# A change to a kernel

A Trainium2 kernel in raw Bass. Each change is traced through the code before it is run; then its result is given, and at the end why.

## The inputs

From the reference program:

~~~python
kernel_name = 'mk_adj_seq_d1_adj_r2_39fcec'
_drawn_inputs = setup_inputs
def setup_inputs(seed: int=0):
    np.random.seed(seed)
    _w = jnp.asarray
    def _rec_inputs():
        import jax
        import jax.numpy as jnp
        _gk = jax.random.key(seed)
        x = 0.0003765 + 1 * jax.random.normal(jax.random.fold_in(_gk, 1), (64, 128, 256), jnp.float32)
        _w = (1.0 + jnp.arange(128, dtype=jnp.float32)) ** (-0.5)
        _w = _w / _w.mean()
        _pij = jnp.clip(0.0625 * _w[:, None] * _w[None, :], 0.0, 1.0)
        _a = jax.random.uniform(jax.random.fold_in(_gk, 2), (64, 128, 128)) < _pij
        adj = _a.astype(jnp.int32)
        return (x, adj)
    x, adj = _rec_inputs()
    def _L0_gnn_setup():
        import jax, jax.numpy as jnp
        import numpy as np
        B, N, H, D = (8, 512, 256, 4)
        EPS = 1e-08
        LN_EPS = 1e-05
        def _linear(x, W, b):
            return x @ W.T + b
        key = jax.random.key(seed)
        ks = jax.random.split(key, 20)
        inp = {'adj': jax.random.randint(ks[0], (B, N, N), 0, D + 1, dtype=jnp.int32), 'relative_pos': jax.random.randint(ks[1], (B, N, N), 0, 16, dtype=jnp.int32), 'hid': jax.random.normal(ks[2], (B, N, H), dtype=jnp.float32), 'Wd': jax.random.normal(ks[3], (H, D * H), dtype=jnp.float32) * (1.0 / np.sqrt(D * H)), 'bd': jnp.zeros((H,), jnp.float32)}
        s = 1.0 / np.sqrt(H)
        for i, nm in enumerate(['ri', 'rh', 'zi', 'zh', 'ni', 'nh']):
            inp['W' + nm] = jax.random.normal(ks[4 + i], (H, H), dtype=jnp.float32) * s
            inp['b' + nm] = jnp.zeros((H,), jnp.float32)
        inp['gamma'] = jnp.ones((H,), jnp.float32)
        inp['beta'] = jnp.zeros((H,), jnp.float32)
        return inp
    _L0_gnn_all = _L0_gnn_setup()
    _L0_gnn_in = {k: v for k, v in _L0_gnn_all.items() if k in ('Wd', 'bd', 'Wri', 'bri', 'Wrh', 'brh', 'Wzi', 'bzi', 'Wzh', 'bzh', 'Wni', 'bni', 'Wnh', 'bnh', 'gamma', 'beta')}
    del _L0_gnn_all
    return {'x': x, 'adj': adj, 'L0_gnn_Wd': _L0_gnn_in['Wd'], 'L0_gnn_bd': _L0_gnn_in['bd'], 'L0_gnn_Wri': _L0_gnn_in['Wri'], 'L0_gnn_bri': _L0_gnn_in['bri'], 'L0_gnn_Wrh': _L0_gnn_in['Wrh'], 'L0_gnn_brh': _L0_gnn_in['brh'], 'L0_gnn_Wzi': _L0_gnn_in['Wzi'], 'L0_gnn_bzi': _L0_gnn_in['bzi'], 'L0_gnn_Wzh': _L0_gnn_in['Wzh'], 'L0_gnn_bzh': _L0_gnn_in['bzh'], 'L0_gnn_Wni': _L0_gnn_in['Wni'], 'L0_gnn_bni': _L0_gnn_in['bni'], 'L0_gnn_Wnh': _L0_gnn_in['Wnh'], 'L0_gnn_bnh': _L0_gnn_in['bnh'], 'L0_gnn_gamma': _L0_gnn_in['gamma'], 'L0_gnn_beta': _L0_gnn_in['beta']}
def setup_inputs(seed=0):
    import zlib
    import numpy as np
    out = dict(_drawn_inputs(seed))
    spreads = {'L0_gnn_bd': (0.0, 0.1),
     'L0_gnn_bri': (0.0, 0.66),
     'L0_gnn_brh': (0.0, 0.615),
     'L0_gnn_bzi': (0.0, 0.1),
     'L0_gnn_bzh': (0.0, 0.1),
     'L0_gnn_bni': (0.0, 0.1),
     'L0_gnn_bnh': (0.0, 0.1),
     'L0_gnn_gamma': (1.0, 0.2),
     'L0_gnn_beta': (0.0, 0.1)}
    factors = {'L0_gnn_Wri': 2.797}
    for name, (base, spread) in spreads.items():
        noise = np.random.default_rng([zlib.crc32(name.encode()), seed]).standard_normal(out[name].shape)
        drawn = base * np.exp(spread * noise) if base else spread * noise
        out[name] = jnp.asarray(drawn.astype(out[name].dtype))
    for name, factor in factors.items():
        out[name] = (out[name] * factor).astype(out[name].dtype)
    return out
~~~

## The kernel

This version passes the check below. Parts that the changes do not touch are left out, as marked.

~~~python
import concourse.bass as bass
from concourse import mybir
from contextlib import ExitStack
GRAPHS, N, H, D = 64, 128, 256, 4
EPS, LN_EPS = 1e-8, 1e-5
HC = H // 128
PAIRS = GRAPHS // 2
LAG_GATES = 2
LAG_MIX = LAG_GATES + 1
LAG_NORM = LAG_MIX + 1
STEPS = PAIRS + LAG_NORM
XRING = 4
BODY = XRING
FIRST = 6
ROUNDS = 6
LAST = FIRST + ROUNDS * BODY
GATE = 3 * 128
A21, A22, A11, A12, S1, S3, S2, S4 = range(8)
# ... lines 19 to 24 stand in the diff
    ctx = ExitStack()
    with ctx:
        def sb(name, shape, dt=f32):
            return ctx.enter_context(nc.sbuf_tensor(name, shape, dt))
        def bank(name):
            return ctx.enter_context(nc.psum_tensor(name, [128, 512], f32))
        def sem(name):
            return ctx.enter_context(nc.semaphore(name))
        wd_hi = sb("wd_hi", [128, HC, D * H], f32r)
        wd_lo = sb("wd_lo", [128, HC, D * H], f32r)
        wx_hi = sb("wx_hi", [128, WBLOCKS, GATE], f32r)
        wx_lo = sb("wx_lo", [128, WBLOCKS, GATE], f32r)
        wo_hi = sb("wo_hi", [128, WBLOCKS, GATE], f32r)
        wo_lo = sb("wo_lo", [128, WBLOCKS, GATE], f32r)
# ... lines 39 to 41 left out
        bd_rows = sb("bd_rows", [128, H])
        vec_rows = sb("vec_rows", [128, 4 * H])
        gamma_rows, beta_rows = slice(2 * H, 3 * H), slice(3 * H, 4 * H)
# ... lines 45 to 48 left out
        x_f = sb("x_f", [128, 2, 8, N])
        x_hi = sb("x_hi", [128, XRING, 8, N], f32r)
        x_lo = sb("x_lo", [128, XRING, 8, N], f32r)
        adj_in = sb("adj_in", [128, 2, 2 * N], i32)
        x_rows = sb("x_rows", [128, 2, 2, H])
        masks = sb("masks", [128, 2, 2, D, N], f32r)
        y_hi = sb("y_hi", [128, 2, D * H], f32r)
        y_lo = sb("y_lo", [128, 2, D * H], f32r)
        counts = sb("counts", [128, 2, 2, D])
        rcount = sb("rcount", [128, 2, 2, D])
        ratio = sb("ratio", [128, 2, 2, 2])
        out_rows = sb("out_rows", [128, 2, H])
        o_sums = sb("o_sums", [128, 5, N])
        o_hi = sb("o_hi", [128, 2, 7, N], f32r)
        o_lo = sb("o_lo", [128, 2, 7, N], f32r)
        stats = sb("stats", [128, 2, 6])
        mean_var = sb("mean_var", [128, 2, 2])
        var_eps = sb("var_eps", [128, 2])
        rstd = sb("rstd", [128, 2])
        shared = sb("shared", [128, 8 * H + 2 * 8 * GATE])
        wd_f = shared[:, 0:8 * H].rearrange("p (c f) -> p c f", c=HC)
        wx_f = shared[:, 8 * H:8 * H + 8 * GATE].rearrange("p (b f) -> p b f", b=8)
        wo_f = shared[:, 8 * H + 8 * GATE:8 * H + 16 * GATE].rearrange("p (b f) -> p b f", b=8)
        def later(at, parts):
            return shared[:, at:at + parts * 512]
# ... lines 74 to 80 stand in the diff
        z_part = later(5632, 1)
        u3_sb = later(7168, 1)
        normed = later(6144, 2).rearrange("p (k g f) -> p k g f", k=2, g=2)
        more_vec = x_rows[:, :, :, :].rearrange("p k g f -> p (k g f)")
        y_bank = [bank("y_bank0"), bank("y_bank1")]
        p_bank = bank("p_bank")
        alpha = bank("alpha")
        beta = bank("beta")
        gamma = bank("gamma")
        t_bank = bank("t_bank")
        mix = bank("mix")
        x_loaded = [sem("x_loaded0"), sem("x_loaded1")]
        adj0_loaded = sem("adj0_loaded")
        adj_loaded = [sem("adj_loaded0"), sem("adj_loaded1")]
        rows_loaded = [sem("rows_loaded0"), sem("rows_loaded1")]
        wd_loaded = [sem(f"wd_loaded{t}") for t in range(2 * HC)]
        wx_loaded = sem("wx_loaded")
        wo_loaded = sem("wo_loaded")
# ... lines 99 to 104 left out
        banks_marked = sem("banks_marked")
        wd_hi_ready = sem("wd_hi_ready")
        wd_ready = sem("wd_ready")
        wx_sum = sem("wx_sum")
        wo_sum = sem("wo_sum")
# ... lines 110 to 125 stand in the diff
        rcount_ready = sem("rcount_ready")
        ratio_ready = sem("ratio_ready")
        y_done = [sem("y0_done"), sem("y1_done")]
        yhi_ready = [sem("yhi0_ready"), sem("yhi1_ready")]
        ylo_ready = [sem("ylo0_ready"), sem("ylo1_ready")]
        p_first = sem("p_first")
        p_scaled = sem("p_scaled")
        p_done = sem("p_done")
        half_ready = sem("half_ready")
# ... lines 135 to 149 left out
        p7_done = sem("p7_done")
        p4_done = sem("p4_done")
        p3_done = sem("p3_done")
        u2_ready = sem("u2_ready")
        u3_ready = sem("u3_ready")
# ... lines 155 to 160 left out
        pre_ready = sem("pre_ready")
# ... lines 162 to 166 left out
        mv_ready = sem("mv_ready")
        ve_ready = sem("ve_ready")
        rstd_ready = sem("rstd_ready")
        scaled_ready = sem("scaled_ready")
        result_ready = sem("result_ready")
# ... lines 172 to 179 left out
        def has_pair(k):
            return 0 <= k < PAIRS
        def half(b):
            return slice(b * 512, (b + 1) * 512)
        def split_lo(dst, full, hi):
            return dst, full, hi.bitcast(f32), ALU.subtract
        def label_masks(k, d):
            src = adj_in[:, k % 2, :].rearrange("p (g m) -> p g m", g=2)
            return masks[:, k % 2, :, d, :], src, float(d + 1), None, ALU.is_equal
# ... lines 189 to 192 left out
        def _(sp):
            def load_x(k, index):
                sp.dma_start(x_f[:, k % 2, 0:4, :], xT[index].rearrange("p (b n) -> p b n", b=4))\
                    .then_inc(x_loaded[k % 2], 16)
            def load_adj(k, index):
                sp.dma_start(adj_in[:, k % 2, :], adjT[index]).then_inc(adj_loaded[k % 2], 16)
            load_x(0, 0)
            load_wd(sp, 0, 0)
            load_wd(sp, 1, 0)
            load_wd(sp, 1, 1)
            sp.dma_start(bd_rows[:, :], bd.partition_broadcast(128)).then_inc(bd_loaded, 16)
            load_x(1, 1)
            for part, dst, signal in ((0, wx_f, wx_loaded), (1, wo_f, wo_loaded)):
                src = wgT[part].rearrange("p (b f) -> p b f", b=4)
                sp.dma_start(dst[:, 0:PLAIN, :], src[:, 0:PLAIN, :]).then_inc(signal, 16)
                sp.dma_start(dst[:, B12, :], src[:, PLAIN, :]).then_inc(signal, 16)
            load_adj(1, 1)
            sp.dma_start(vec_rows[:, :], vectors[0:4 * H].partition_broadcast(128)).then_inc(vec_loaded, 16)
# ... lines 211 to 217 stand in the diff
                k = i - LAG_GATES
                if has_pair(k):
                    if k == 0:
                        sp.wait_ge(bias_ready, 1)
                    if k >= 2:
                        sp.wait_ge(from_ready, up(k - 1))
                    sp.dma_start(x_rows[:, k % 2, :, :], x[up(k)].rearrange("p (g f) -> p g f", g=2))\
                        .then_inc(rows_loaded[k % 2], 16)
                j = i - LAG_NORM
                if has_pair(j):
                    sp.wait_ge(result_ready, up(2 * j + 2, 2))
                    sp.dma_start(out[up(j)].rearrange("p (g f) -> p g f", g=2), normed[:, j % 2, :, :])\
                        .then_inc(stored[j % 2], 16)
            run_steps(sp, step)
            for slot in range(2):
                sp.wait_ge(stored[slot], 16 * PAIRS // 2)
        @block.tensor
        def _(pe):
# ... lines 236 to 245 left out
            def step(i, up):
                q = i - LAG_GATES
                def y(g, b):
                    if not has_pair(i):
                        return
                    if b == 0 and g == 0:
                        if i == 0:
                            pe.wait_ge(xlo0_ready, 1)
                        else:
                            pe.wait_ge(xlo_ready, up(i))
                    if 2 * i + g >= 1:
                        pe.wait_ge(ylo_ready[b], up(2 * i + g, 2))
                    for c in range(HC):
# ... lines 259 to 261 left out
                        done = three_passes(y_bank[b][:, :], x_hi[:, i % XRING, blk, :], x_lo[:, i % XRING, blk, :],
# ... lines 263 to 265 left out
                def count(k):
                    pe.wait_ge(masks_ready, up(D * (k + 1), D))
                    if k >= 2:
                        pe.wait_ge(olo_ready, up(k - 1))
                    elif k == 1:
                        pe.wait_ge(counts_ready, 1)
                    for g in range(2):
                        halves = masks[:, k % 2, g, :, :].bitcast(bf16).rearrange("n d (m t) -> n d m t", t=2)
                        for d in range(D):
                            last = nc.tensor.matmul(t_bank[:, g * D + d:g * D + d + 1], halves[:, d, :, 1],
                                                    ones_bf[:, :], start=True, stop=True)
                    last.then_inc(count_done, 1)
                def p_part(k, g, second):
                    at = 2 * k + g
                    if second:
                        pe.wait_ge(p_scaled, up(2 * at + 2, 4))
                    else:
                        pe.wait_ge(ylo_ready[0], up(at + 1, 2))
                        pe.wait_ge(ylo_ready[1], up(at + 1, 2))
                        if at >= 1:
                            pe.wait_ge(out_ready, up(at, 2))
                    for b in range(2):
                        d = 2 * b + second
                        for part in (y_hi, y_lo):
                            first = not second and b == 0 and part is y_hi
                            last = nc.tensor.matmul(p_bank[:, b * H:(b + 1) * H], masks[:, k % 2, g, d, :],
                                                    part[:, g, d * H:(d + 1) * H], start=first,
                                                    stop=(part is y_lo),
                                                    skip_group_check=second or b == 1)
# ... lines 295 to 306 stand in the diff
                        pe.wait_ge(oslo_ready, up(q + 1))
                    return three_passes(dst[:, 128:512], o_hi[:, q % 2, left - 1, :], o_lo[:, q % 2, left - 1, :],
# ... lines 309 to 322 stand in the diff
                if has_pair(i - 1):
                    pe.wait_ge(out_ready, up(2 * i, 2))
                    if i < PAIRS:
                        pe.wait_ge(counts_ready, up(i + 1))
                    for g in range(2):
                        for c in range(HC):
                            last = nc.tensor.transpose(t_bank[:, (2 * g + c) * N:(2 * g + c + 1) * N],
                                                       out_rows[:, g, c * N:(c + 1) * N], ident[:, :])
                    last.then_inc(t_done, 1)
                if has_pair(q):
                    pe.wait_ge(beta_seeded, up(q + 1))
                    product(alpha, S2, T2).then_inc(p6_done, 1)
                    product(beta, A12, B21).then_inc(p2_done, 1)
# ... lines 336 to 340 left out
                if has_pair(q):
                    pe.wait_ge(u2_ready, up(q + 1))
                    product(alpha, S3, T3).then_inc(p7_done, 1)
# ... lines 344 to 346 left out
                if has_pair(q):
                    pe.wait_ge(u3_ready, up(q + 1))
                    product(alpha, A22, T4).then_inc(p4_done, 1)
                    pe.wait_ge(c22_ready, up(q + 1))
                    product(gamma, S4, B22).then_inc(p3_done, 1)
                if has_pair(i):
                    p_part(i, 1, False)
                if has_pair(i + 1):
                    count(i + 1)
# ... lines 356 to 377 stand in the diff
                        nc.scalar.activation(y_hi[:, g, half(b)], y_bank[b][:, :], ACT.Copy)\
                            .then_inc(yhi_ready[b], 1)
                def scale(k, g):
                    act.wait_ge(p_first, up(2 * k + g + 1, 2))
                    act.wait_ge(ratio_ready, up(k + 1))
                    for b in range(2):
                        nc.scalar.activation(p_bank[:, b * H:(b + 1) * H], p_bank[:, b * H:(b + 1) * H], ACT.Copy,
                                             scale=ratio[:, k % 2, g, b:b + 1]).then_inc(p_scaled, 1)
                if has_pair(i - 1):
                    scale(i - 1, 1)
                if has_pair(q):
                    if q >= 1:
                        act.wait_ge(c12_ready, up(q))
                    else:
                        act.wait_ge(bias_ready, 1)
                        act.wait_ge(banks_marked, 1)
# ... lines 394 to 401 stand in the diff
                        act.wait_ge(c11_ready, up(q))
                    nc.scalar.activation(beta[:, :], alpha[:, :], ACT.Copy).then_inc(beta_seeded, 1)
                if has_pair(m):
                    act.wait_ge(c11_ready, up(m + 1))
                    act.wait_ge(c21_ready, up(m + 1))
                    act.wait_ge(c22_ready, up(m + 1))
                    act.wait_ge(c12_ready, up(m + 1))
                    if m >= 1:
                        act.wait_ge(zpart_ready, up(m))
# ... lines 411 to 417 stand in the diff
                    if m >= 1:
# ... lines 419 to 426 stand in the diff
                        act.wait_ge(p3_done, up(i - 2))
                    nc.scalar.activation(o_hi[:, (i - 1) % 2, 0:3, :],
                                         t_bank[:, N:4 * N].rearrange("p (b n) -> p b n", b=3), ACT.Relu)\
                        .then_inc(ohi_ready, 1)
                    if i >= 2:
                        act.wait_ge(osum_ready, up(4 * (i - 1), 4))
                    nc.scalar.activation(o_sums[:, A21, :], t_bank[:, 0:N], ACT.Relu).then_inc(relu_ready, 1)
                    nc.scalar.activation(t_bank[:, N:4 * N], t_bank[:, N:4 * N], ACT.Relu).then_inc(relu_ready, 1)
                if has_pair(q):
# ... lines 436 to 438 left out
                    nc.scalar.activation(u2_sb[:, :], alpha[:, :], ACT.Copy).then_inc(u2_ready, 1)
                    act.wait_ge(p2_done, up(q + 1))
                    if q >= 1:
                        act.wait_ge(pre_ready, up(q))
                        act.wait_ge(rz_ready, up(q))
                    nc.scalar.activation(c_sb[:, 1, 0, :], beta[:, :], ACT.Copy).then_inc(c11_ready, 1)
                if has_pair(i):
                    scale(i, 0)
                y_high(1, 0)
                if has_pair(q):
                    act.wait_ge(p7_done, up(q + 1))
# ... lines 450 to 475 stand in the diff
                        act.wait_ge(pre_ready, up(q))
                        act.wait_ge(rz_ready, up(q))
                    nc.scalar.activation(c_sb[:, 0, 0, :], alpha[:, :], ACT.Copy).then_inc(c21_ready, 1)
                if has_pair(i - 1):
# ... lines 480 to 484 left out
                    nc.scalar.activation(alpha[:, :], vec_rows[:, 0:512], ACT.Copy).then_inc(alpha_loaded, 1)
            run_steps(act, step)
        @block.vector
        def _(dve):
            dve.wait_ge(xhi_ready, 1)
            nc.vector.tensor_tensor(*split_lo(x_lo[:, 0, 0:4, :], x_f[:, 0, 0:4, :], x_hi[:, 0, 0:4, :]))\
                .then_inc(xlo0_ready, 1)
            for b in range(2):
                for c in range(HC):
                    dve.wait_ge(wd_hi_ready, b * HC + c + 1)
                    nc.vector.tensor_tensor(*split_lo(wd_lo[:, c, half(b)], wd_f[:, c, half(b)],
                                                      wd_hi[:, c, half(b)])).then_inc(wd_ready, 1)
            dve.wait_ge(adj0_loaded, 16)
            for d in range(D):
                nc.vector.tensor_scalar(*label_masks(0, d)).then_inc(masks_ready, 1)
            def step(i, up):
                q, m, j = i - LAG_GATES, i - LAG_MIX, i - LAG_NORM
                def y_low(g, b):
                    if has_pair(i):
                        dve.wait_ge(yhi_ready[b], up(2 * i + g + 1, 2))
                        nc.vector.tensor_tensor(*split_lo(y_lo[:, g, half(b)], y_bank[b][:, :], y_hi[:, g, half(b)]))\
                            .then_inc(ylo_ready[b], 1)
                def sum_labels(k, g):
                    dve.wait_ge(p_done, up(2 * k + g + 1, 2))
                    if k >= 1:
                        dve.wait_ge(t_done, up(k))
                    nc.vector.scalar_tensor_tensor(out_rows[:, g, :], p_bank[:, 0:H], rcount[:, k % 2, g, 1:2],
                                                   bd_rows[:, :], ALU.mult, ALU.add).then_inc(half_ready, 1)
# ... lines 513 to 530 stand in the diff
                        dve.wait_ge(mv_ready, up(2 * m, 2))
                    nc.vector.bn_stats(stats[:, g, :], mix[:, g * H:(g + 1) * H]).then_inc(stats_ready[g], 1)
                def norm_sums(g):
# ... lines 534 to 545 stand in the diff
                    for g in range(2):
                        dve.wait_ge(scaled_ready, up(2 * j + g + 1, 2))
                        nc.vector.scalar_tensor_tensor(normed[:, j % 2, g, :], mix[:, g * H:(g + 1) * H],
                                                       rstd[:, g:g + 1], vec_rows[:, beta_rows],
                                                       ALU.mult, ALU.add).then_inc(result_ready, 1)
# ... lines 551 to 566 stand in the diff
                    dve.wait_ge(rn_ready, up(m + 1))
# ... lines 568 to 582 stand in the diff
                    if i >= 2:
                        dve.wait_ge(oslo_ready, up(i - 1))
                    nc.vector.tensor_tensor(o_sums[:, S1 - 3, :], o_sums[:, A21, :], blocks[:, A22, :], ALU.add)\
                        .then_inc(osum_ready, 1)
                    nc.vector.tensor_tensor(o_sums[:, S3 - 3, :], o_sums[:, A21, :], blocks[:, A11, :], ALU.subtract)\
                        .then_inc(osum_ready, 1)
                    dve.wait_ge(osum_ready, up(4 * i - 2, 4))
                    nc.vector.tensor_tensor(o_sums[:, S2 - 3, :], o_sums[:, S1 - 3, :], blocks[:, A11, :],
                                            ALU.subtract).then_inc(osum_ready, 1)
                    dve.wait_ge(ohi_ready, up(i))
                    nc.vector.tensor_tensor(*split_lo(o_lo[:, (i - 1) % 2, 0:3, :], blocks[:, 1:4, :],
                                                      o_hi[:, (i - 1) % 2, 0:3, :])).then_inc(olo_ready, 1)
# ... lines 595 to 612 stand in the diff
                    if q >= 1:
                        dve.wait_ge(pre_ready, up(q))
                        dve.wait_ge(rz_ready, up(q))
                    nc.vector.tensor_tensor(c_sb[:, 0, 1, :], gamma[:, :], u3_sb[:, :], ALU.add).then_inc(c22_ready, 1)
# ... lines 617 to 625 left out
                if i == 0:
                    dve.wait_ge(wx_loaded, 32)
                    nc.vector.tensor_tensor(wx_f[:, T1, :], wx_f[:, B12, :], wx_f[:, B11, :], ALU.subtract)\
                        .then_inc(wx_sum, 1)
                    nc.vector.tensor_tensor(wx_f[:, T3, :], wx_f[:, B12, :], wx_f[:, B22, :], ALU.subtract)\
                        .then_inc(wx_sum, 1)
                    dve.wait_ge(wx_sum, 2)
                    nc.vector.tensor_tensor(wx_f[:, T2, :], wx_f[:, B22, :], wx_f[:, T1, :], ALU.subtract)\
                        .then_inc(wx_sum, 1)
# ... lines 635 to 640 stand in the diff
                        .then_inc(bias_part, 1)
                    nc.vector.tensor_tensor(more_vec[:, 128:GATE], more_vec[:, 128:GATE], more_vec[:, 768:1024],
                                            ALU.add).then_inc(bias_part, 1)
# ... lines 644 to 652 stand in the diff
                    if q >= 1:
# ... lines 654 to 661 stand in the diff
            nc.gpsimd.memset(zeros_bf[:, :], 0.0).then_inc(zeros_ready, 1)
            nc.gpsimd.memset(power[:, :], -0.5).then_inc(ident_zero, 1)
            nc.gpsimd.memset(ident[:, :], 0.0).then_inc(ident_zero, 1)
            load_wd(pool, 0, 1)
            pool.dma_start(adj_in[:, 0, :], adjT[0]).then_inc(adj0_loaded, 16)
            nc.gpsimd.memset(ones_bf[:, :], 1.0)
            nc.gpsimd.memset(ln_eps[:, :], LN_EPS)
# ... lines 669 to 699 stand in the diff
                    if m >= 1:
                        pool.wait_ge(zpart_ready, up(m))
                    nc.gpsimd.tensor_tensor(from_n[:, :], x_rows[:, m % 2, :, :].rearrange("p g f -> p (g f)"), n_sb[:, :],
                                            ALU.subtract).then_inc(from_ready, 1)
                    pool.wait_ge(from_ready, up(m + 1))
                    if m >= 1:
                        pool.wait_ge(mix_ready, up(m))
# ... lines 707 to 718 stand in the diff
                        .then_inc(wo_sum, 1)
                    nc.gpsimd.tensor_tensor(wo_f[:, T3, :], wo_f[:, B12, :], wo_f[:, B22, :], ALU.subtract)\
                        .then_inc(wo_sum, 1)
                    pool.wait_ge(wo_sum, 2)
                    nc.gpsimd.tensor_tensor(wo_f[:, T2, :], wo_f[:, B22, :], wo_f[:, T1, :], ALU.subtract)\
                        .then_inc(wo_sum, 1)
# ... lines 725 to 735 stand in the diff
                        pool.wait_ge(p3_done, up(i - 2))
                    nc.gpsimd.tensor_tensor(*split_lo(o_lo[:, (i - 1) % 2, 3:7, :], o_sums[:, 1:5, :],
                                                      o_hi[:, (i - 1) % 2, 3:7, :])).then_inc(oslo_ready, 1)
                if has_pair(m):
                    pool.wait_ge(mv_ready, up(2 * m + 2, 2))
                    nc.gpsimd.tensor_tensor(var_eps[:, :], mean_var[:, :, 1], ln_eps[:, :], ALU.add)\
                        .then_inc(ve_ready, 1)
                    if m >= 1:
                        pool.wait_ge(result_ready, up(2 * m, 2))
# ... lines 745 to 747 left out
def kernel(x, adj, L0_gnn_Wd, L0_gnn_bd, L0_gnn_Wri, L0_gnn_bri, L0_gnn_Wrh, L0_gnn_brh, L0_gnn_Wzi, L0_gnn_bzi,
# ... lines 749 to 760 left out
    xT = np.asarray(x).reshape(PAIRS, 2, N, HC, 128).transpose(0, 4, 1, 3, 2).reshape(PAIRS, 128, 2 * HC * N)
    adjT = np.asarray(adj).reshape(PAIRS, 2, N, N).transpose(0, 3, 1, 2).reshape(PAIRS, N, 2 * N)
    rows = np.asarray(x).reshape(PAIRS, 2, N, H).transpose(0, 2, 1, 3).reshape(PAIRS, N, 2 * H)
    wd = np.asarray(L0_gnn_Wd).reshape(H, D, H).transpose(1, 0, 2).reshape(D * H, H)
# ... lines 765 to 779 left out
    args.append(nc.dram_tensor("out", (PAIRS, N, 2 * H), mybir.dt.float32, kind="ExternalOutput").ap())
    gnn_kernel(nc, *args)
    res = run_bass_kernel_spmd(nc, [{f"in_{n}": a for n, a in arrays.items()}], core_ids=[0])
    return res.results[0]["out"].reshape(PAIRS, N, 2, H).transpose(0, 2, 1, 3).reshape(GRAPHS, N, H)
~~~

## The check

Each version is built for the chip and then run in the instruction-level simulator with its race detector on. The run must end, and the outputs must be finite and agree with the reference within bounds. A version can fail by a data race, a semaphore race, a deadlock, NaN or inf, wrong values, a read of memory that it has not written, or a refusal by the build. The simulator fills memory that was never written with NaN and refuses most reads of bytes that still belong to an earlier tile.

## Change 1, to the kernel above

~~~diff
--- before.py
+++ after.py
@@ -19,6 +19,7 @@
 B11, B21, B22, T1, T2, T3, T4, B12 = range(8)
 WBLOCKS = 7
 PLAIN = 3
+ASKED = (B11, T1, T2, B21, T3, T4, B22)
 def gnn_kernel(nc, x, xT, adjT, wdT, wgT, bd, vectors, out):
     f32, f32r, bf16, i32 = mybir.dt.float32, mybir.dt.float32r, mybir.dt.bfloat16, mybir.dt.int32
     ALU, ACT = mybir.AluOpType, mybir.ActivationFunctionType
@@ -74,7 +75,6 @@
         c_sb = later(0, 4).rearrange("p (g j f) -> p g j f", g=2, j=2)
         rz_sb = later(2048, 2).rearrange("p (g j f) -> p g j f", g=2, j=2)
         u2_sb = later(3072, 1)
-        rn_sb = later(3584, 1)
         pre_n = later(4096, 1)
         n_sb = later(4608, 1)
         from_n = later(5120, 1)
@@ -110,16 +110,15 @@
         wx_hi_ready = sem("wx_hi_ready")
         wo_hi_ready = sem("wo_hi_ready")
         wx_ready = sem("wx_ready")
-        wo_plain_ready = sem("wo_plain_ready")
-        wo_sums_ready = sem("wo_sums_ready")
+        wo_ready = sem("wo_ready")
         bias_part = sem("bias_part")
         bias_ready = sem("bias_ready")
         xhi_ready = sem("xhi_ready")
         xlo0_ready = sem("xlo0_ready")
         xlo_ready = sem("xlo_ready")
         xsum_ready = sem("xsum_ready")
-        xshi_ready = sem("xshi_ready")
-        xslo_ready = sem("xslo_ready")
+        xshi0_ready = sem("xshi0_ready")
+        xslo0_ready = sem("xslo0_ready")
         masks_ready = sem("masks_ready")
         count_done = sem("count_done")
         counts_ready = sem("counts_ready")
@@ -211,7 +210,11 @@
             sp.dma_start(more_vec[:, :], vectors[4 * H:8 * H].partition_broadcast(128)).then_inc(vec_loaded, 16)
             def step(i, up):
                 if has_pair(i + 2):
-                    sp.wait_ge(xsum_ready, up(3 * i + 3, 3))
+                    if i == 0:
+                        sp.wait_ge(xlo0_ready, 1)
+                        sp.wait_ge(xslo0_ready, 1)
+                    else:
+                        sp.wait_ge(xlo_ready, up(i))
                     load_x(i, up(i + 2))
                     sp.wait_ge(masks_ready, up(D * (i + 1), D))
                     load_adj(i, up(i + 2))
@@ -295,12 +298,12 @@
                     last.then_inc(p_done if second else p_first, 1)
                 def product(dst, left, w):
                     slot = q % XRING
+                    if q == 0:
+                        pe.wait_ge(wx_ready, ASKED.index(w) + 1)
                     three_passes(dst[:, 0:GATE], x_hi[:, slot, left, :], x_lo[:, slot, left, :],
                                  wx_hi[:, w, :], wx_lo[:, w, :])
-                    if q == 0 and w <= B22:
-                        pe.wait_ge(wo_plain_ready, 1)
-                    elif q == 0:
-                        pe.wait_ge(wo_sums_ready, w - B22)
+                    if q == 0:
+                        pe.wait_ge(wo_ready, ASKED.index(w) + 1)
                     if w <= B22 and left != S4:
                         pe.wait_ge(olo_ready, up(q + 1))
                     else:
@@ -309,14 +312,13 @@
                                         wo_hi[:, w, :], wo_lo[:, w, :])
                 y(0, 0)
                 if has_pair(q):
-                    if q == 0:
-                        pe.wait_ge(wx_ready, 2)
                     pe.wait_ge(alpha_loaded, up(q + 1))
                     product(alpha, A11, B11).then_inc(p1_done, 1)
                 if has_pair(i - 1):
                     p_part(i - 1, 1, True)
                 if has_pair(q):
-                    pe.wait_ge(xslo_ready, up(q + 1))
+                    if q == 0:
+                        pe.wait_ge(xslo0_ready, 1)
                     pe.wait_ge(gamma_loaded, up(q + 1))
                     product(gamma, S1, T1).then_inc(p5_done, 1)
                 y(0, 1)
@@ -356,22 +358,31 @@
             run_steps(pe, step)
         @block.scalar
         def _(act):
-            def split_plain(k, slot_free, loaded):
-                act.wait_ge(x_loaded[k % 2], loaded)
-                if slot_free is not None:
-                    act.wait_ge(p3_done, slot_free)
-                nc.scalar.activation(x_hi[:, k % XRING, 0:4, :], x_f[:, k % 2, 0:4, :], ACT.Copy)\
-                    .then_inc(xhi_ready, 1)
             act.wait_ge(ident_zero, 1)
             nc.scalar.activation(warm[:, :], power[:, 0:1], ACT.Sigmoid)
-            split_plain(0, None, 16)
+            act.wait_ge(x_loaded[0], 16)
+            nc.scalar.activation(x_hi[:, 0, 0:4, :], x_f[:, 0, 0:4, :], ACT.Copy).then_inc(xhi_ready, 1)
             for b in range(2):
                 for c in range(HC):
                     act.wait_ge(wd_loaded[b * HC + c], 16)
                     nc.scalar.activation(wd_hi[:, c, half(b)], wd_f[:, c, half(b)], ACT.Copy)\
                         .then_inc(wd_hi_ready, 1)
+            act.wait_ge(xsum_ready, 3)
+            nc.scalar.activation(x_hi[:, 0, 4:8, :], x_f[:, 0, 4:8, :], ACT.Copy).then_inc(xshi0_ready, 1)
             def step(i, up):
                 q, m = i - LAG_GATES, i - LAG_MIX
+                def weights_x(w):
+                    if w <= B22:
+                        act.wait_ge(wx_loaded, 32)
+                    else:
+                        act.wait_ge(wx_sum, 4)
+                    nc.scalar.activation(wx_hi[:, w, :], wx_f[:, w, :], ACT.Copy).then_inc(wx_hi_ready, 1)
+                def weights_o(w):
+                    if w <= B22:
+                        act.wait_ge(wo_loaded, 32)
+                    else:
+                        act.wait_ge(wo_sum, 4)
+                    nc.scalar.activation(wo_hi[:, w, :], wo_f[:, w, :], ACT.Copy).then_inc(wo_hi_ready, 1)
                 def y_high(g, b):
                     if has_pair(i):
                         act.wait_ge(y_done[b], up(2 * i + g + 1, 2))
@@ -394,8 +405,11 @@
                     nc.scalar.activation(gamma[:, :], bias_step[:, :], ACT.Copy).then_inc(gamma_loaded, 1)
                 y_high(0, 0)
                 if i == 1:
-                    act.wait_ge(wx_sum, 4)
-                    nc.scalar.activation(wx_hi[:, T1:B12, :], wx_f[:, T1:B12, :], ACT.Copy).then_inc(wx_hi_ready, 1)
+                    weights_x(T2)
+                    weights_o(B11)
+                if i == 2:
+                    weights_x(B22)
+                    weights_o(T3)
                 if has_pair(q):
                     act.wait_ge(p1_done, up(q + 1))
                     if q >= 1:
@@ -411,7 +425,11 @@
                         act.wait_ge(rn_ready, up(m))
                     nc.scalar.activation(rz_sb[:, :, :, :], c_sb[:, :, :, 128:GATE], ACT.Sigmoid).then_inc(rz_ready, 1)
                 if has_pair(i + 1):
-                    split_plain(i + 1, up(i - 2) if i >= 3 else None, up(16 * ((i + 1) // 2 + 1), 8))
+                    k = i + 1
+                    act.wait_ge(xsum_ready, up(3 * k + 3, 3))
+                    if k >= XRING:
+                        act.wait_ge(p3_done, up(i - 2))
+                    nc.scalar.activation(x_hi[:, k % XRING, :, :], x_f[:, k % 2, :, :], ACT.Copy).then_inc(xhi_ready, 1)
                 y_high(0, 1)
                 if has_pair(m):
                     act.wait_ge(pre_ready, up(m + 1))
@@ -419,8 +437,10 @@
                         act.wait_ge(mix_ready, up(m))
                     nc.scalar.activation(n_sb[:, :], pre_n[:, :], ACT.Tanh).then_inc(tanh_ready, 1)
                 if i == 1:
-                    act.wait_ge(wo_loaded, 32)
-                    nc.scalar.activation(wo_hi[:, 0:PLAIN, :], wo_f[:, 0:PLAIN, :], ACT.Copy).then_inc(wo_hi_ready, 1)
+                    weights_o(T1)
+                    weights_x(B21)
+                if i == 2:
+                    weights_o(T4)
                 if has_pair(i - 1):
                     act.wait_ge(t_done, up(i))
                     if i >= 4:
@@ -450,26 +470,25 @@
                     if q >= 1:
                         act.wait_ge(c22_ready, up(q))
                     nc.scalar.activation(u3_sb[:, :], alpha[:, :], ACT.Copy).then_inc(u3_ready, 1)
-                if i == 1:
-                    act.wait_ge(wo_sum, 4)
-                    nc.scalar.activation(wo_hi[:, T1:B12, :], wo_f[:, T1:B12, :], ACT.Copy).then_inc(wo_hi_ready, 1)
+                if i == 0:
+                    weights_x(B11)
+                if i == 1:
+                    weights_x(T3)
+                    weights_o(T2)
+                if i == 2:
+                    weights_o(B22)
                 if has_pair(i - 1):
                     act.wait_ge(osum_ready, up(4 * i, 4))
                     if i >= 4:
                         act.wait_ge(p3_done, up(i - 2))
                     nc.scalar.activation(o_hi[:, (i - 1) % 2, 3:7, :], o_sums[:, 1:5, :], ACT.Copy)\
                         .then_inc(oshi_ready, 1)
-                for k in (0, 1) if i == 0 else (i + 1,):
-                    if has_pair(k):
-                        act.wait_ge(xsum_ready, up(3 * k + 3, 3))
-                        if k >= XRING:
-                            act.wait_ge(p3_done, up(i - 2))
-                        nc.scalar.activation(x_hi[:, k % XRING, 4:8, :], x_f[:, k % 2, 4:8, :], ACT.Copy)\
-                            .then_inc(xshi_ready, 1)
                 y_high(1, 1)
                 if i == 0:
-                    act.wait_ge(wx_loaded, 32)
-                    nc.scalar.activation(wx_hi[:, 0:PLAIN, :], wx_f[:, 0:PLAIN, :], ACT.Copy).then_inc(wx_hi_ready, 1)
+                    weights_x(T1)
+                if i == 1:
+                    weights_o(B21)
+                    weights_x(T4)
                 if has_pair(q):
                     act.wait_ge(p4_done, up(q + 1))
                     if q >= 1:
@@ -513,18 +532,21 @@
                     dve.wait_ge(half_ready, up(2 * k + g + 1, 2))
                     nc.vector.scalar_tensor_tensor(out_rows[:, g, :], p_bank[:, H:2 * H], rcount[:, k % 2, g, 3:4],
                                                    out_rows[:, g, :], ALU.mult, ALU.add).then_inc(out_ready, 1)
-                def invert_counts(k):
+                def count_add(k):
                     dve.wait_ge(count_done, up(k + 1))
                     if k >= 2:
+                        dve.wait_ge(half_ready, up(2 * k - 2, 2))
+                    nc.vector.tensor_scalar(counts[:, k % 2, :, :], t_bank[:, 0:2 * D].rearrange("p (g d) -> p g d", g=2),
+                                            EPS, None, ALU.add).then_inc(counts_ready, 1)
+                def count_invert(k):
+                    dve.wait_ge(counts_ready, up(k + 1))
+                    if k >= 2:
                         dve.wait_ge(out_ready, up(2 * k - 2, 2))
-                    at = counts[:, k % 2, :, :]
-                    nc.vector.tensor_scalar(at, t_bank[:, 0:2 * D].rearrange("p (g d) -> p g d", g=2), EPS, None,
-                                            ALU.add).then_inc(counts_ready, 1)
-                    dve.wait_ge(counts_ready, up(k + 1))
-                    nc.vector.reciprocal(rcount[:, k % 2, :, :], at).then_inc(rcount_ready, 1)
+                    nc.vector.reciprocal(rcount[:, k % 2, :, :], counts[:, k % 2, :, :]).then_inc(rcount_ready, 1)
+                def count_ratio(k):
                     dve.wait_ge(rcount_ready, up(k + 1))
-                    nc.vector.tensor_tensor(ratio[:, k % 2, :, :], rcount[:, k % 2, :, 0:4:2], at[:, :, 1:4:2],
-                                            ALU.mult).then_inc(ratio_ready, 1)
+                    nc.vector.tensor_tensor(ratio[:, k % 2, :, :], rcount[:, k % 2, :, 0:4:2],
+                                            counts[:, k % 2, :, 1:4:2], ALU.mult).then_inc(ratio_ready, 1)
                 def norm_stats(g):
                     dve.wait_ge(mix_ready, up(m + 1))
                     if m >= 1:
@@ -534,12 +556,31 @@
                     dve.wait_ge(vec_loaded, 32)
                     dve.wait_ge(stats_ready[g], up(m + 1))
                     nc.vector.bn_aggr(mean_var[:, g, :], stats[:, g, :]).then_inc(mv_ready, 1)
+                def weights_x(w):
+                    dve.wait_ge(wx_hi_ready, ASKED.index(w) + 1)
+                    nc.vector.tensor_tensor(*split_lo(wx_lo[:, w, :], wx_f[:, w, :], wx_hi[:, w, :])).then_inc(wx_ready, 1)
+                def make_masks():
+                    dve.wait_ge(adj_loaded[(i + 1) % 2], up(16 * ((i + 2) // 2), 8))
+                    if i >= 1:
+                        dve.wait_ge(p_done, up(2 * i, 2))
+                    for d in range(D):
+                        nc.vector.tensor_scalar(*label_masks(i + 1, d)).then_inc(masks_ready, 1)
+                def norm_centre(g):
+                    dve.wait_ge(mv_ready, up(2 * j + 2, 2))
+                    nc.vector.scalar_tensor_tensor(mix[:, g * H:(g + 1) * H], mix[:, g * H:(g + 1) * H],
+                                                   mean_var[:, g, 0:1], vec_rows[:, gamma_rows],
+                                                   ALU.subtract, ALU.mult).then_inc(scaled_ready, 1)
+                if has_pair(i):
+                    count_add(i)
                 if has_pair(j):
-                    dve.wait_ge(mv_ready, up(2 * j + 2, 2))
-                    for g in range(2):
-                        nc.vector.scalar_tensor_tensor(mix[:, g * H:(g + 1) * H], mix[:, g * H:(g + 1) * H],
-                                                       mean_var[:, g, 0:1], vec_rows[:, gamma_rows],
-                                                       ALU.subtract, ALU.mult).then_inc(scaled_ready, 1)
+                    norm_centre(0)
+                if has_pair(i):
+                    count_invert(i)
+                if has_pair(j):
+                    norm_centre(1)
+                if has_pair(i):
+                    count_ratio(i)
+                if has_pair(j):
                     dve.wait_ge(rstd_ready, up(j + 1))
                     if j >= 2:
                         dve.wait_ge(stored[j % 2], up(16 * (j // 2), 8))
@@ -551,16 +592,20 @@
                 y_low(0, 0)
                 if i == 1:
                     dve.wait_ge(bd_loaded, 16)
-                    dve.wait_ge(wx_hi_ready, 1)
-                    nc.vector.tensor_tensor(*split_lo(wx_lo[:, 0:PLAIN, :], wx_f[:, 0:PLAIN, :], wx_hi[:, 0:PLAIN, :]))\
-                        .then_inc(wx_ready, 1)
+                if has_pair(i + 1) and i >= 2:
+                    make_masks()
                 if has_pair(i - 1):
                     sum_labels(i - 1, 1)
+                if i == 1:
+                    weights_x(T1)
+                if i == 2:
+                    weights_x(T3)
                 if has_pair(m):
                     dve.wait_ge(rz_ready, up(m + 1))
                     if m >= 1:
                         dve.wait_ge(pre_ready, up(m))
-                    nc.vector.tensor_tensor(rn_sb[:, :].rearrange("p (g j f) -> p g j f", g=2, j=2),
+                        dve.wait_ge(result_ready, up(2 * m, 2))
+                    nc.vector.tensor_tensor(mix[:, :].rearrange("p (g j f) -> p g j f", g=2, j=2),
                                             c_sb[:, :, :, 0:128],
                                             rz_sb[:, :, 0, :].rearrange("p g (j f) -> p g j f", j=2), ALU.mult)\
                         .then_inc(rn_ready, 1)
@@ -568,15 +613,13 @@
                     if m >= 1:
                         dve.wait_ge(tanh_ready, up(m))
                     nc.vector.tensor_tensor(pre_n[:, :].rearrange("p (g j f) -> p g j f", g=2, j=2),
-                                            rn_sb[:, :].rearrange("p (g j f) -> p g j f", g=2, j=2),
+                                            mix[:, :].rearrange("p (g j f) -> p g j f", g=2, j=2),
                                             c_sb[:, :, :, GATE:512], ALU.add).then_inc(pre_ready, 1)
                 y_low(0, 1)
-                if i == 0:
-                    invert_counts(0)
-                if i == 1:
-                    dve.wait_ge(wx_hi_ready, 2)
-                    nc.vector.tensor_tensor(*split_lo(wx_lo[:, T1:B12, :], wx_f[:, T1:B12, :], wx_hi[:, T1:B12, :]))\
-                        .then_inc(wx_ready, 1)
+                if i == 1:
+                    weights_x(T2)
+                if i == 2:
+                    weights_x(T4)
                 if has_pair(i - 1):
                     blocks = t_bank[:, :].rearrange("p (b n) -> p b n", b=4)
                     dve.wait_ge(relu_ready, up(2 * i, 2))
@@ -595,18 +638,17 @@
                     dve.wait_ge(osum_ready, up(4 * i - 1, 4))
                     nc.vector.tensor_tensor(o_sums[:, S4 - 3, :], blocks[:, A12, :], o_sums[:, S2 - 3, :],
                                             ALU.subtract).then_inc(osum_ready, 1)
-                if has_pair(i + 1):
-                    dve.wait_ge(adj_loaded[(i + 1) % 2], up(16 * ((i + 2) // 2), 8))
-                    if i >= 1:
-                        dve.wait_ge(p_done, up(2 * i, 2))
-                    for d in range(D):
-                        nc.vector.tensor_scalar(*label_masks(i + 1, d)).then_inc(masks_ready, 1)
                 if has_pair(m):
                     dve.wait_ge(zpart_ready, up(m + 1))
-                    if m >= 1:
-                        dve.wait_ge(result_ready, up(2 * m, 2))
+                    dve.wait_ge(pre_ready, up(m + 1))
                     nc.vector.tensor_tensor(mix[:, :], z_part[:, :], n_sb[:, :], ALU.add).then_inc(mix_ready, 1)
                 y_low(1, 0)
+                if i < 2:
+                    make_masks()
+                if i == 1:
+                    weights_x(B21)
+                if i == 2:
+                    weights_x(B22)
                 if has_pair(q):
                     dve.wait_ge(p5_done, up(q + 1))
                     dve.wait_ge(u3_ready, up(q + 1))
@@ -635,6 +677,7 @@
                     dve.wait_ge(wx_sum, 3)
                     nc.vector.tensor_tensor(wx_f[:, T4, :], wx_f[:, B21, :], wx_f[:, T2, :], ALU.subtract)\
                         .then_inc(wx_sum, 1)
+                    weights_x(B11)
                 if i == 1:
                     dve.wait_ge(vec_loaded, 32)
                     nc.vector.tensor_tensor(vec_rows[:, 128:GATE], vec_rows[:, 128:GATE], more_vec[:, 512:768], ALU.add)\
@@ -644,9 +687,6 @@
                     dve.wait_ge(bias_part, 2)
                     nc.vector.tensor_tensor(bias_step[:, :], more_vec[:, 0:512], vec_rows[:, 0:512], ALU.subtract)\
                         .then_inc(bias_ready, 1)
-                    dve.wait_ge(wo_hi_ready, 1)
-                    nc.vector.tensor_tensor(*split_lo(wo_lo[:, 0:PLAIN, :], wo_f[:, 0:PLAIN, :], wo_hi[:, 0:PLAIN, :]))\
-                        .then_inc(wo_plain_ready, 1)
                 if has_pair(q):
                     dve.wait_ge(p3_done, up(q + 1))
                     dve.wait_ge(u2_ready, up(q + 1))
@@ -654,8 +694,6 @@
                         dve.wait_ge(pre_ready, up(q))
                         dve.wait_ge(rz_ready, up(q))
                     nc.vector.tensor_tensor(c_sb[:, 1, 1, :], gamma[:, :], u2_sb[:, :], ALU.add).then_inc(c12_ready, 1)
-                if has_pair(i + 1):
-                    invert_counts(i + 1)
             run_steps(dve, step)
         @block.gpsimd
         def _(pool):
@@ -669,31 +707,41 @@
             pool.wait_ge(ident_zero, 2)
             nc.gpsimd.affine_select(out=ident[:, :], in_=ident[:, :], compare_op=ALU.not_equal, fill=1.0,
                                     base=0, pattern=[[-1, 128]], channel_multiplier=1).then_inc(const_ready, 1)
+            def sum_blocks(k, up, loaded):
+                a = x_f[:, k % 2, :, :]
+                pool.wait_ge(x_loaded[k % 2], loaded)
+                if k == 2:
+                    pool.wait_ge(xslo0_ready, 1)
+                elif k >= 2:
+                    pool.wait_ge(xlo_ready, up(k - 2))
+                nc.gpsimd.tensor_tensor(a[:, S1, :], a[:, A21, :], a[:, A22, :], ALU.add).then_inc(xsum_ready, 1)
+                pool.wait_ge(xsum_ready, up(3 * k + 1, 3))
+                nc.gpsimd.tensor_tensor(a[:, S3:S2 + 1, :], a[:, A21:S1 + 1:4, :],
+                                        a[:, A11, :].unsqueeze(1).broadcast_to([128, 2, N]), ALU.subtract)\
+                    .then_inc(xsum_ready, 1)
+                pool.wait_ge(xsum_ready, up(3 * k + 2, 3))
+                nc.gpsimd.tensor_tensor(a[:, S4, :], a[:, A12, :], a[:, S2, :], ALU.subtract).then_inc(xsum_ready, 1)
+            sum_blocks(0, lambda n, k=1: n, 16)
+            pool.wait_ge(xshi0_ready, 1)
+            nc.gpsimd.tensor_tensor(*split_lo(x_lo[:, 0, 4:8, :], x_f[:, 0, 4:8, :], x_hi[:, 0, 4:8, :]))\
+                .then_inc(xslo0_ready, 1)
             def step(i, up):
                 q, m = i - LAG_GATES, i - LAG_MIX
-                def sum_blocks(k):
-                    a = x_f[:, k % 2, :, :]
-                    if k == 0:
-                        pool.wait_ge(xlo0_ready, 1)
-                    else:
-                        pool.wait_ge(xlo_ready, up(k))
-                    if k >= 2:
-                        pool.wait_ge(xslo_ready, up(k - 1))
-                    nc.gpsimd.tensor_tensor(a[:, S1, :], a[:, A21, :], a[:, A22, :], ALU.add).then_inc(xsum_ready, 1)
-                    pool.wait_ge(xsum_ready, up(3 * k + 1, 3))
-                    nc.gpsimd.tensor_tensor(a[:, S3:S2 + 1, :], a[:, A21:S1 + 1:4, :],
-                                            a[:, A11, :].unsqueeze(1).broadcast_to([128, 2, N]), ALU.subtract)\
-                        .then_inc(xsum_ready, 1)
-                    pool.wait_ge(xsum_ready, up(3 * k + 2, 3))
-                    nc.gpsimd.tensor_tensor(a[:, S4, :], a[:, A12, :], a[:, S2, :], ALU.subtract).then_inc(xsum_ready, 1)
-                def split_sums(k):
-                    pool.wait_ge(xshi_ready, up(k + 1))
-                    nc.gpsimd.tensor_tensor(*split_lo(x_lo[:, k % XRING, 4:8, :], x_f[:, k % 2, 4:8, :],
-                                                      x_hi[:, k % XRING, 4:8, :])).then_inc(xslo_ready, 1)
+                def weights_o(w):
+                    pool.wait_ge(wo_hi_ready, ASKED.index(w) + 1)
+                    nc.gpsimd.tensor_tensor(*split_lo(wo_lo[:, w, :], wo_f[:, w, :], wo_hi[:, w, :])).then_inc(wo_ready, 1)
                 if has_pair(i + 1):
-                    pool.wait_ge(xhi_ready, up(i + 2))
-                    nc.gpsimd.tensor_tensor(*split_lo(x_lo[:, (i + 1) % XRING, 0:4, :], x_f[:, (i + 1) % 2, 0:4, :],
-                                                      x_hi[:, (i + 1) % XRING, 0:4, :])).then_inc(xlo_ready, 1)
+                    k = i + 1
+                    sum_blocks(k, up, up(16 * (k // 2 + 1), 8))
+                    pool.wait_ge(xhi_ready, up(k + 1))
+                    nc.gpsimd.tensor_tensor(*split_lo(x_lo[:, k % XRING, :, :], x_f[:, k % 2, :, :],
+                                                      x_hi[:, k % XRING, :, :])).then_inc(xlo_ready, 1)
+                if i == 1:
+                    for w in (B11, T1, T2):
+                        weights_o(w)
+                if i == 2:
+                    for w in (B21, T3, T4, B22):
+                        weights_o(w)
                 if has_pair(m):
                     pool.wait_ge(tanh_ready, up(m + 1))
                     pool.wait_ge(rows_loaded[m % 2], up(16 * (m // 2 + 1), 8))
@@ -707,12 +755,6 @@
                     nc.gpsimd.tensor_tensor(z_part[:, :].rearrange("p (g f) -> p g f", g=2), rz_sb[:, :, 1, :],
                                             from_n[:, :].rearrange("p (g f) -> p g f", g=2), ALU.mult)\
                         .then_inc(zpart_ready, 1)
-                for k in (0, 1) if i == 0 else (i + 1,):
-                    if has_pair(k):
-                        sum_blocks(k)
-                for k in (0, 1) if i == 0 else (i + 1,):
-                    if has_pair(k):
-                        split_sums(k)
                 if i == 0:
                     pool.wait_ge(wo_loaded, 32)
                     nc.gpsimd.tensor_tensor(wo_f[:, T1, :], wo_f[:, B12, :], wo_f[:, B11, :], ALU.subtract)\
@@ -725,11 +767,6 @@
                     pool.wait_ge(wo_sum, 3)
                     nc.gpsimd.tensor_tensor(wo_f[:, T4, :], wo_f[:, B21, :], wo_f[:, T2, :], ALU.subtract)\
                         .then_inc(wo_sum, 1)
-                if i == 1:
-                    pool.wait_ge(wo_hi_ready, 2)
-                    for w in (T1, T2, T3, T4):
-                        nc.gpsimd.tensor_tensor(*split_lo(wo_lo[:, w, :], wo_f[:, w, :], wo_hi[:, w, :]))\
-                            .then_inc(wo_sums_ready, 1)
                 if has_pair(i - 1):
                     pool.wait_ge(oshi_ready, up(i))
                     if i >= 4:
~~~

### Trace

1. Hunks in order.
- `ASKED` is added, giving the order of seven weight blocks.
- `rn_sb` is removed.
- `wo_plain_ready` and `wo_sums_ready` become `wo_ready`. `xshi_ready` and `xslo_ready` become `xshi0_ready` and `xslo0_ready`.
- The SP load of `x_f` now waits on `xlo_ready`.
- PE `product` waits on `wx_ready` and `wo_ready` by `ASKED.index(w) + 1` at q = 0.
- ACT splits weights block by block over steps 0, 1 and 2, and splits x in one instruction.
- DVE splits the counts into three parts, spreads out `weights_x`, moves the masks, and uses bank `mix` as r·n scratch.
- Pool sums x blocks at the start of a step and splits `wo` blocks in steps 1 and 2.

2. Do the `ASKED` counts match the issue orders? B11, B21, B22, T1, T2, T3, T4, B12 are 0..7.
- ACT x order: B11, T1 (i=0); T2, B21, T3, T4 (i=1); B22 (i=2).
- DVE x order: B11 (i=0); T1, T2, B21 (i=1); T3, T4, B22 (i=2).
- ACT o order: B11, T1, T2, B21 (i=1); T3, T4, B22 (i=2).
- Pool o order: B11, T1, T2, then B21, T3, T4, B22.
- PE asks B11, T1, T2, B21, T3, T4, B22.

All five agree with `ASKED`, so the numbers 1 to 7 name the right blocks.

3. Can the weight waits form a cycle? At i=0 DVE makes four `wx_sum` and then waits `wx_hi_ready` 1. ACT does B11 before `y_high(1, 1)`, and T1, which needs `wx_sum` 4, after it, so DVE can reach the sums. At i=2 PE's T3 product needs `wo_ready` 5. ACT's `weights_o(T3)` comes right after `y_high(0, 0)`, so Pool's fifth split does not depend on p7. B22's high part comes after ACT's `p7_done` wait, and only the last product asks for it. Pool's third-pair `xhi_ready` comes after ACT's `p1_done` wait, and p1 needs only `wo_ready` 1. No cycle appears.

4. x buffers. `load_x(0, 2)` waits `xlo0_ready` and `xslo0_ready`. At i=1, `load_x(1, 3)` waits `xlo_ready` 1, the whole low split of pair 1, which itself follows `xhi_ready` 2. Pool's `sum_blocks(2)` waits `xslo0_ready` and the slot's second load. For k=4 the ring slot 0 is guarded by ACT's `p3_done >= 1` at i=3, and Pool writes `x_lo` only after that `xhi_ready`. The reuse is ordered.

5. Counts and masks. `count_add(i)` needs `count_done` i+1, made by PE at the end of step i-1 from masks made by DVE in step i-1. Step 0's first count is in left-out lines. PE's transposes overwrite `t_bank` only after `counts_ready` i+1. `make_masks` at i=2 waits `p_done` 4, the same value that `sum_labels(1, 1)` needs next. `counts` slot reuse waits `half_ready` 2k-2. These hold.

6. Bank `mix` as scratch. At m >= 1 the r·n write waits `result_ready` 2m, the last reader of the previous pair. `pre_n` reads it after `rn_ready`, and the final sum waits `pre_ready` m+1. Only one PSUM operand enters each of these instructions. Legal and ordered.

7. The riskiest subject is the `shared` overlay, because low splits of `wx_f` and `wo_f` now run in step 2, when pair 0's temporaries begin. Columns: `wx_f` starts at 2048, so B22 is 2816..3199 and T1 3200..3583. `wo_f` starts at 5120, so T3 is 7040..7423 and T4 7424..7807. `u2_sb` is 3072..3583 and `u3_sb` is 7168..7679.

8. `u3_sb` against `wo_f` T4: the shared columns are 7424..7679. At i=2 (q=0) ACT writes `u3_sb` after `act.wait_ge(p7_done, 1)`; the other wait, `c22_ready`, is only for q >= 1. Pool reads T4 in `weights_o(T4)`, which signals `wo_ready` 6. What does p7 imply? `product(alpha, S3, T3)` waits `wx_ready` 5, `wo_ready` 5 and `oslo_ready` 1. `wo_ready` 5 is the T3 split. `oslo_ready` 1 is from Pool step 1, while the T4 split is in Pool step 2. PE's x wait for pair 2 is `xlo_ready` 2, also Pool step 1.

9. Could another route put the T4 read before the write? ACT's step 2 waits on Pool through `xsum_ready` 12, raised before Pool's `weights_o` calls. ACT's own `weights_o(T4)` orders only the start of Pool's read, through `wo_hi_ready` 6. DVE's step 2 waits `oslo_ready` 1; its `zpart_ready` wait needs m >= 0, which is false. Nothing printed waits `wo_ready` 6 before the `u3_sb` write; PE's wait for 6 belongs to the T4 product, and that follows `u3_ready`. Before the change, Pool's T4 split was in step 1 ahead of `oslo_ready` 1, which PE awaited. That link is gone. The read and write are unordered: a data race, though in time Pool may usually win.

10. `u2_sb` against `wx_f` B22: the shared columns are 3072..3199. ACT writes `u2_sb` at i=2 behind p6 (the exact wait is in left-out lines), then issues `y_high(1, 0)`. DVE's `weights_x(B22)` follows `y_low(1, 0)`, which waits `yhi_ready[0]` 6, raised by that `y_high`. ScalarE is strict FIFO per the Trainium skill's PSUM page, and this one also depends on `y_done`. So DVE reads B22's last 128 columns after u2 has replaced them. ACT took the high part earlier, so `wx_lo` becomes u2 minus the high weight, and high plus low equals u2. The x part of the S4·B22 product is then wrong in its last 128 columns for every pair. This is finite and surfaces only at the output comparison.

11. Other overlays. `wx_f` T3 and T4 (3968..4735) are read by DVE in step 2, and `pre_n` is written by DVE in step 3. `n_sb` is written in step 3 after `pre_ready`. `from_n` and `z_part` are written by Pool in step 3, after its step-2 splits and its waits on later semaphores. `c_sb` stays in 0..2047, over `wd_f`, which finished in the preamble.

12. Weighing: two faults sit in step 2. The B22 overwrite corrupts values on every schedule and shows at the end. The T4 read has no ordering with the `u3_sb` write, and a detector working from semaphore order meets it during the run, before outputs are compared. Forecast: the check reports a data race first, with wrong values as the alternative should the detector look only at overlap in time.

Verdict before the run: it fails with a data race (chance of passing: 3 in 100).

### Result

The version failed with a data race.

~~~text
RaceCondition: Single-core race (core 0)
WRITE(shared) without proper synchronization with prior op READ(shared) which is Pool instruction #40, but this WRITE is only synchronized with Pool instructions through #39.
Prior Instruction I-3811 :  PL TensorTensor wait:S[wo_hi_ready]>=6 out=[dt.float32r@wo_lo_set+2304:[[2688, 128], [1, 384]]] in=[dt.float32@shared_set+7424:[[8192, 128], [1, 384]], dt.float32@wo_hi_set+2304:[[2688, 128], [1, 384]]] op=AluOpType.subtract  update:S[wo_ready]++1
Current Instruction I-1946 : ACT Activation wait:S[p7_done]>=1 out=[dt.float32@shared_set+7168:[[8192, 128], [1, 512]]] in=[dt.float32@alpha_set:[[512, 128], [1, 512]], 0, 1, 0] func=ActivationFunctionType.Copy  update:S[u3_ready]++1
~~~

## Trying a fix

Steps 8 and 9 found it: I-1946 writes `u3_sb` (7168) over T4 at 7424, which Pool #40, I-3811, reads; `p7_done` covers only #39. Step 10 adds `u2_sb` over B22. Both temporaries need columns whose splits precede p6 and p7: T1 and T2. `normed` makes room.

~~~diff
--- before.py
+++ after.py
@@ -75,11 +75,11 @@
         c_sb = later(0, 4).rearrange("p (g j f) -> p g j f", g=2, j=2)
         rz_sb = later(2048, 2).rearrange("p (g j f) -> p g j f", g=2, j=2)
-        u2_sb = later(3072, 1)
+        u2_sb = later(3200, 1)
         pre_n = later(4096, 1)
         n_sb = later(4608, 1)
         from_n = later(5120, 1)
         z_part = later(5632, 1)
-        u3_sb = later(7168, 1)
-        normed = later(6144, 2).rearrange("p (k g f) -> p k g f", k=2, g=2)
+        u3_sb = later(6272, 1)
+        normed = later(6784, 2).rearrange("p (k g f) -> p k g f", k=2, g=2)
         more_vec = x_rows[:, :, :, :].rearrange("p k g f -> p (k g f)")
         y_bank = [bank("y_bank0"), bank("y_bank1")]
~~~

`u2_sb` takes 3200..3711, whose T1 and T2 reads end by `wx_ready` 3, awaited before p6. `u3_sb` takes 6272..6783, covered by p7's `wo_ready` 5. `normed`, at 6784..7807, is written in step 4, after DVE's `zpart_ready` 1 has followed Pool's step-2 splits. No temporaries overlap, and no wait is added. A later fault in steps 3 or 4, or in left-out lines, remains the main risk; a pass is likely. Chance of passing: 86 in 100.

The patched version passed the check.

The pass shows that, with every move in place, the message is gone and the check reports nothing else in this run; the patched version was not run on a chip. The patch cures: the new columns' splits end before either copy, and nothing of the change is given up. The moves of `u2_sb`, `u3_sb` and `normed` ran together, so the `u2_sb` move is argued, not proven alone. The forecast's p6 wait before the u2 copy is a guess at left-out lines; printed lines order it too, through `ylo_ready[0]` 4 before `y(0, 0)`.

## Why change 1 failed

The deciding rule comes from the detector's message and the code: a write over bytes that another engine reads must be ordered, through semaphores, after the last such read of the old data. The Trainium skill's architecture overview calls unsynced concurrent access to the same memory a real hazard.

Before the change, PE's wait for `oslo_ready` 1 covered T4 and its wait for `wx_ready` 2 covered B22. A chip would get a wrong T4 low part whenever ACT wins (not run).

The trace in hindsight. Steps 8 and 9 decided it, and they hold: the overlap, the count that p7 covers, and the lost `oslo_ready` 1 link.

Step 10 named a second fault, and its order recounts correctly. The exact wait before the u2 copy is left out, but the order does not rest on it: ACT's program order and `yhi_ready[0]` 6 give it. The first run stopped without showing wrong values. The patched version lacks this fault by the code, since u2 now lies on 3200..3711, clear of B22.

Step 5 left the first count to left-out lines. Step 11 passed over `rz_sb` and `normed`.

To carry over. When splits of a staging buffer are moved to later steps and temporaries overlay that buffer, recompute each block's columns against each temporary. Then check that the order before the temporary's first write covers the last read of every block that it overlaps, not just of the block before it.
